# A change to a kernel

A Trainium2 kernel in Tile for eight cores. Each change is traced through the code before it is run; then its result is given, and at the end why.

## The reference

~~~python
import numpy as np
import jax
import jax.numpy as jnp
def _softmax(x, axis=-1):
    return jax.nn.softmax(x, axis=axis)
def _gelu(x):
    return jax.nn.gelu(x, approximate=True)
def _silu(x):
    return jax.nn.silu(x)
def _sigmoid(x):
    return jax.nn.sigmoid(x)
def _layernorm(x, axis=-1, eps=1e-5):
    m = jnp.mean(x, axis=axis, keepdims=True)
    v = jnp.var(x, axis=axis, keepdims=True)
    return (x - m) / jnp.sqrt(v + eps)
def _scatter_add(tgt, idx, src, axis=0):
    return tgt.at[idx].add(src)
def _segment_sum(src, seg, n):
    return jax.ops.segment_sum(src, seg, n)
kernel_name = 'mk_adj_preln_d1_adj_512_4799a3'
def setup_float32(seed: int = 0):
    np.random.seed(seed)
    _w = jnp.asarray
    def _rec_inputs():
        import jax
        import jax.numpy as jnp
        _gk = jax.random.key(0)
        x = -0.0002928 + 1 * jax.random.normal(jax.random.fold_in(_gk, 1), (8192, 512), jnp.float32)
        _a = jax.random.bernoulli(jax.random.fold_in(_gk, 2), 0.000488281, (8192, 8192))
        _a = jnp.logical_or(_a, jnp.swapaxes(_a, -1, -2))
        _a = jnp.logical_or(_a, jnp.eye(8192, dtype=bool))
        _af = _a.astype(jnp.float32)
        _af = _af * jax.random.uniform(jax.random.fold_in(_gk, 3), (8192, 8192), jnp.float32, 0.05, 5.41998)
        adj = _af
        return x, adj
    x, adj = _rec_inputs()
    def _L0_gnn_setup():
        import jax, jax.numpy as jnp
        import numpy as np
        N = 8192
        D = 512
        EPS = 1e-12
        key = jax.random.key(0)
        k1, k2 = jax.random.split(key)
        cur = jax.random.normal(k1, (N, D), dtype=jnp.float32)
        incidence_m = jax.random.normal(k2, (N, N), dtype=jnp.float32)
        return {'cur': cur, 'incidence_m': incidence_m}
    _L0_gnn_all = _L0_gnn_setup()
    _L0_gnn_in = {k: v for k, v in _L0_gnn_all.items() if k in ()}
    del _L0_gnn_all
    return {
        "x": x,
        "adj": adj,
    }
def reference_float32(x, adj):
    import jax
    import jax.numpy as jnp
    def _L0_gnn_ref(cur, incidence_m):
        import jax, jax.numpy as jnp
        import numpy as np
        N = 8192
        D = 512
        EPS = 1e-12
        mask = incidence_m > 0
        head = jax.lax.stop_gradient(mask.astype(incidence_m.dtype))
        head = head / jnp.maximum(jnp.sqrt(jnp.sum(head * head, axis=-1, keepdims=True)), EPS)
        inc = incidence_m + head
        edge_fea = inc @ cur
        edge_degree = jnp.sum(inc, axis=-1, keepdims=True)
        return edge_fea / edge_degree
    h = jnp.maximum(_layernorm(x, axis=-1), 0.0)
    x = x + _L0_gnn_ref(h, adj)
    return x
_drawn_inputs = setup_float32
def setup_float32(seed=0):
    import zlib
    import numpy as np
    out = dict(_drawn_inputs(seed))
    spreads = {}
    factors = {}
    for name, (base, spread) in spreads.items():
        noise = np.random.default_rng([zlib.crc32(name.encode()), seed]).standard_normal(out[name].shape)
        drawn = base * np.exp(spread * noise) if base else spread * noise
        out[name] = jnp.asarray(drawn.astype(out[name].dtype))
    for name, factor in factors.items():
        out[name] = (out[name] * factor).astype(out[name].dtype)
    return out
def setup_inputs():
    return {k: jnp.asarray(v).astype(jnp.bfloat16) for k, v in setup_float32(0).items()}
def reference(**inputs):
    out = reference_float32(**{k: v.astype(jnp.float32) for k, v in inputs.items()})
    return jax.tree.map(lambda v: v.astype(jnp.bfloat16), out)
~~~

## The kernel

This version passes the check below.

~~~python
import concourse.bass as bass
from concourse import mybir
AF = mybir.ActivationFunctionType
ALU = mybir.AluOpType
BF = mybir.dt.bfloat16
F16 = mybir.dt.float16
F32 = mybir.dt.float32
U32 = mybir.dt.uint32
ET = mybir.EngineType
GROUPS = [list(range(8))]
NB = 8
def input_shard_spec():
    return {
        "x": (("core_a", "core_b", "hbm"), None),
        "adj": (("core_a", "core_b", "hbm"), None),
    }
def kernel(tc, ins, outs):
    nc = tc.nc
    x, adj, out = ins["x"], ins["adj"], outs[0]
    adj_v = adj[:, :].rearrange("(b i t) (r q c) -> t b q i r c", b=4, i=32, t=8, r=8, q=4)
    out_v = out[:, :].rearrange("(r p t) d -> t p r d", r=8, p=128)
    with (
        tc.sbuf_pool(name="one", bufs=1) as one,
        tc.sbuf_pool(name="work", bufs=2) as wk,
        tc.psum_pool(name="ps", bufs=2) as pp,
    ):
        nc.scalar.preload_act_table_set("sqrt_and_others")
        xs = one.tile([128, 8, 512], BF, name="xs")
        x_v = x[:, :].rearrange("(p t) d -> p t d", p=128)
        for m in range(4):
            nc.sync.dma_start(out=xs[:, 2 * m:2 * m + 2, :], in_=x_v[:, 2 * m:2 * m + 2, :])
        tiny = one.tile([128, 1], F32, name="tiny")
        nc.vector.memset(tiny[:], -1.1754944e-38)
        epsc = one.tile([128, 1], F32, name="epsc")
        nc.vector.memset(epsc[:], 1e-5)
        half = one.tile([128, 1], F32, name="half")
        nc.vector.memset(half[:], 4096.0)
        Bq = one.tile([128, 128], BF, name="Bq")
        nc.gpsimd.memset(Bq[:], 1.0)
        for q in range(4):
            v = Bq[32 * q:32 * q + 32, :].rearrange("p (b i) -> p b i", b=4)
            nc.gpsimd.affine_select(out=v, in_=v, compare_op=ALU.is_equal, fill=0.0, base=0,
                                    pattern=[[0, 4], [-1, 32]], channel_multiplier=1)
        sel = one.tile([128, 2, 4], F32, name="sel")
        nc.vector.memset(sel[:], 0.0)
        for q in range(4):
            nc.vector.memset(sel[32 * q:32 * q + 32, :, q:q + 1], 1.0)
        Hs = [one.tile([128, 8, 1024], BF, name=f"H{m}") for m in range(4)]
        A, S, RP, DEG, AT, PS, PC = {}, {}, {}, {}, {}, {}, {}
        def load(b):
            A[b] = []
            for i in range(4):
                a = wk.tile([128, 8, 256], BF, name="a", bufs=8)
                for q in range(4):
                    nc.sync.dma_start(out=a[32 * q:32 * q + 32, :, :], in_=adj_v[b, i, q])
                A[b].append(a[:].rearrange("p r c -> p (r c)"))
        def sign(b, i, cnt):
            sg = wk.tile([128, 2048], BF, name="sg", bufs=1)
            nc.scalar.activation(sg[:], A[b][i], AF.Sign, bias=tiny[:], accum_out=cnt[:, i:i + 1])
        def count_cast(b, cnt):
            ch = wk.tile([128, 4], F16, name="ch")
            nc.vector.tensor_copy(out=ch[:], in_=cnt[:])
            return ch
        def count_mm(b, ch):
            pc = pp.tile([128, 4], F32, name="pc", bufs=1)
            nc.tensor.matmul(pc[:], Bq[:], ch[:], start=True, stop=True)
            s = wk.tile([128, 4], F32, name="s")
            nc.scalar.activation(s[:], pc[:], AF.Sqrt, bias=half[:], scale=0.5)
            S[b] = s
        def recip_s(b):
            s = S[b]
            nc.vector.tensor_scalar(out=s[:], in0=s[:], scalar1=1e-12, scalar2=None, op0=ALU.max)
            nc.vector.reciprocal(s[:], s[:])
        def inc_start(b):
            AT[b] = wk.tile([128, 4, 8, 128], U32, name="AT")
            RP[b] = wk.tile([128, 4], F32, name="rp")
        def head(b, i):
            hd = wk.tile([128, 2048], BF, name="hd", bufs=4)
            nc.vector.tensor_scalar(out=hd[:], in0=A[b][i], scalar1=0.0, scalar2=S[b][:, i:i + 1],
                                    op0=ALU.is_gt, op1=ALU.mult)
            return hd
        def add(b, i, hd, on_dve):
            if on_dve:
                nc.vector.tensor_tensor_reduce(out=hd[:], in0=A[b][i], in1=hd[:], scale=1.0, scalar=0.0,
                                               op0=ALU.add, op1=ALU.add, accum_out=RP[b][:, i:i + 1])
            else:
                nc.vector.tensor_tensor(out=hd[:], in0=A[b][i], in1=hd[:], op=ALU.add)
        def rowsum(b, i, hd):
            sg = wk.tile([128, 2048], BF, name="sg", bufs=1)
            nc.scalar.activation(sg[:], hd[:], AF.Copy, accum_out=RP[b][:, i:i + 1])
        def transp(b, i, hd):
            src = hd[:].bitcast(U32).rearrange("p (r c m) -> p m r c", r=8, c=32)
            nc.vector.transpose(out=AT[b][:, :, :, 32 * i:32 * i + 32], in_=src)
        def inc_heads(b):
            inc_start(b)
            hds = [head(b, 0), head(b, 1)]
            for i in range(4):
                add(b, i, hds[i], i == 3)
                if i + 2 < 4:
                    hds.append(head(b, i + 2))
            return hds
        def rowsums(b, hds):
            for i in range(3):
                rowsum(b, i, hds[i])
        def transps(b, hds):
            for i in range(4):
                transp(b, i, hds[i])
        def mm(b, k0, k1):
            if k0 == 0:
                PS[b] = pp.tile([128, 512], F32, name="ps", bufs=3)
            for k in range(k0, k1):
                m, r, e = k // 16, (k // 2) % 8, k % 2
                w = AT[b][:, m, r, :].bitcast(BF).rearrange("p (i e) -> p i e", e=2)
                nc.tensor.matmul(PS[b][:], w[:, :, e], Hs[m][:, r, 512 * e:512 * e + 512],
                                 start=(k == 0), stop=(k == 63))
        def deg_prep(b):
            hl2 = wk.tile([128, 2, 4], BF, name="hl2")
            nc.vector.tensor_copy(out=hl2[:, 0, :], in_=RP[b][:])
            nc.vector.tensor_tensor(out=hl2[:, 1, :], in0=RP[b][:], in1=hl2[:, 0, :], op=ALU.subtract)
            return hl2
        def deg_mm(b, hl2):
            pd = pp.tile([128, 8], F32, name="pd", bufs=1)
            nc.tensor.matmul(pd[:], Bq[:], hl2[:].rearrange("p a b -> p (a b)"), start=True, stop=True)
            return pd
        def deg_fin(b, pd):
            dj = wk.tile([128, 8], F32, name="dj")
            deg = wk.tile([128, 1], F32, name="deg")
            nc.vector.tensor_tensor_reduce(out=dj[:], in0=pd[:], in1=sel[:].rearrange("p a b -> p (a b)"),
                                           scale=1.0, scalar=0.0, op0=ALU.mult, op1=ALU.add, accum_out=deg[:])
            nc.vector.reciprocal(deg[:], deg[:])
            DEG[b] = deg
        def fin(b):
            o = wk.tile([128, 512], BF, name="o")
            nc.vector.scalar_tensor_tensor(out=o[:], in0=PS[b][:], scalar=DEG[b][:], in1=xs[:, b, :],
                                           op0=ALU.mult, op1=ALU.add)
            recv = wk.tile([128, 8, 512], BF, name="recv")
            with tc.collective(replica_groups=GROUPS, sems=1, shared_outs=[recv[:]]) as cc:
                inc = cc.remote_dma_broadcast_einops(recv[:], o[:], remote_sem=cc.sems[0],
                                                     repeat="R p f -> S p R f")
                cc.wait_inc(cc.sems[0], inc, acquire=[recv[:]])
            nc.gpsimd.dma_start(out=out_v[b], in_=recv[:])
        with tc.manual_schedule(engines={ET.PE, ET.DVE, ET.Activation, ET.SP}):
            load(0)
            load(1)
            st = one.tile([128, 8, 6], F32, name="st")
            mv = one.tile([128, 8, 2], F32, name="mv")
            rstd = one.tile([128, 8], F32, name="rstd")
            nmr = one.tile([128, 8], F32, name="nmr")
            cnt0 = wk.tile([128, 4], F32, name="cnt")
            with tc.collective(replica_groups=GROUPS, sems=4, shared_outs=[h[:] for h in Hs]) as cc:
                for m in range(4):
                    hl = one.tile([128, 1024], BF, name=f"hl{m}")
                    for e in range(2):
                        t = 2 * m + e
                        nc.vector.bn_stats(out=st[:, t, :], in_=xs[:, t, :])
                        nc.vector.bn_aggr(out=mv[:, t, :], in_=st[:, t, :])
                    tt = slice(2 * m, 2 * m + 2)
                    nc.scalar.activation(rstd[:, tt], mv[:, tt, 1], AF.Sqrt, bias=epsc[:])
                    nc.vector.reciprocal(rstd[:, tt], rstd[:, tt])
                    nc.vector.scalar_tensor_tensor(out=nmr[:, tt], in0=mv[:, tt, 0], scalar=-1.0, in1=rstd[:, tt],
                                                   op0=ALU.mult, op1=ALU.mult)
                    for e in range(2):
                        t = 2 * m + e
                        nc.scalar.activation(hl[:, 512 * e:512 * e + 512], xs[:, t, :], AF.Relu,
                                             bias=nmr[:, t:t + 1], scale=rstd[:, t:t + 1])
                    inc = cc.remote_dma_broadcast_einops(Hs[m][:], hl[:], remote_sem=cc.sems[m],
                                                         repeat="R p f -> S p R f")
                    cc.wait_inc(cc.sems[m], inc, acquire=[Hs[m][:]])
            for i in range(4):
                sign(0, i, cnt0)
            count_mm(0, count_cast(0, cnt0))
            recip_s(0)
            hds = inc_heads(0)
            transps(0, hds)
            cnt1 = wk.tile([128, 4], F32, name="cnt")
            for i in range(4):
                sign(1, i, cnt1)
            count_mm(1, count_cast(1, cnt1))
            rowsums(0, hds)
            for b in range(NB):
                if b + 2 < NB:
                    load(b + 2)
                ch = None
                if b + 1 < NB:
                    recip_s(b + 1)
                    hds = inc_heads(b + 1)
                    if b + 2 < NB:
                        cnt = wk.tile([128, 4], F32, name="cnt")
                        for i in range(4):
                            sign(b + 2, i, cnt)
                        ch = count_cast(b + 2, cnt)
                    rowsums(b + 1, hds)
                hl2 = deg_prep(b)
                if b > 0:
                    fin(b - 1)
                if b + 1 < NB:
                    transps(b + 1, hds)
                mm(b, 0, 48)
                if ch is not None:
                    count_mm(b + 2, ch)
                mm(b, 48, 56)
                pd = deg_mm(b, hl2)
                mm(b, 56, 64)
                deg_fin(b, pd)
            fin(NB - 1)
~~~

## The check

Each version is built for the chip and then run in the instruction-level simulator with its race detector on. The run must end, and the outputs must be finite and agree with the reference within bounds. A version can fail by a data race, a semaphore race, a deadlock, NaN or inf, wrong values, a read of memory that it has not written, or a refusal by the build. The simulator fills memory that was never written with NaN and refuses most reads of bytes that still belong to an earlier tile. Tile gives a tile its slot at its first write; tiles of one tag take their slots in the order in which the code first writes them, while other ready work may be reordered; a deadlock over slots is found when the kernel is built.

## Change 1, to the kernel above

~~~diff
--- before.py
+++ after.py
@@ -17,8 +17,9 @@
 def kernel(tc, ins, outs):
     nc = tc.nc
     x, adj, out = ins["x"], ins["adj"], outs[0]
-    adj_v = adj[:, :].rearrange("(b i t) (r q c) -> t b q i r c", b=4, i=32, t=8, r=8, q=4)
-    out_v = out[:, :].rearrange("(r p t) d -> t p r d", r=8, p=128)
+    adj_v = adj[:, :].rearrange("(i m c e) (r q f) -> m e q c i r f", i=4, m=4, c=32, e=2, r=8, q=4)
+    out_v = out[:, :].rearrange("(r i m c e) d -> m e i c r d", r=8, i=4, m=4, c=32, e=2)
+    x_v = x[:, :].rearrange("(i m c e) d -> m i c e d", i=4, m=4, c=32, e=2)
     with (
         tc.sbuf_pool(name="one", bufs=1) as one,
         tc.sbuf_pool(name="work", bufs=2) as wk,
@@ -26,9 +27,7 @@
     ):
         nc.scalar.preload_act_table_set("sqrt_and_others")
         xs = one.tile([128, 8, 512], BF, name="xs")
-        x_v = x[:, :].rearrange("(p t) d -> p t d", p=128)
-        for m in range(4):
-            nc.sync.dma_start(out=xs[:, 2 * m:2 * m + 2, :], in_=x_v[:, 2 * m:2 * m + 2, :])
+        A, S, SQ, RP, DEG, AT, PS = {}, {}, {}, {}, {}, {}, {}
         tiny = one.tile([128, 1], F32, name="tiny")
         nc.vector.memset(tiny[:], -1.1754944e-38)
         epsc = one.tile([128, 1], F32, name="epsc")
@@ -45,88 +44,68 @@
         nc.vector.memset(sel[:], 0.0)
         for q in range(4):
             nc.vector.memset(sel[32 * q:32 * q + 32, :, q:q + 1], 1.0)
-        Hs = [one.tile([128, 8, 1024], BF, name=f"H{m}") for m in range(4)]
-        A, S, RP, DEG, AT, PS, PC = {}, {}, {}, {}, {}, {}, {}
-        def load(b):
-            A[b] = []
-            for i in range(4):
-                a = wk.tile([128, 8, 256], BF, name="a", bufs=8)
+        Ht = [one.tile([128, 8, 512], BF, name=f"H{t}") for t in range(8)]
+        def load(b, eng):
+            A[b] = wk.tile([128, 4, 8, 256], BF, name="a", bufs=3)
+            for i in range(4):
                 for q in range(4):
-                    nc.sync.dma_start(out=a[32 * q:32 * q + 32, :, :], in_=adj_v[b, i, q])
-                A[b].append(a[:].rearrange("p r c -> p (r c)"))
+                    eng.dma_start(out=A[b][32 * q:32 * q + 32, i], in_=adj_v[b // 2, b % 2, q, :, i])
+        def flat(b, i):
+            return A[b][:, i].rearrange("p r f -> p (r f)")
+        def junk():
+            return pp.tile([128, 2048], F32, name="junk", bufs=1)
         def sign(b, i, cnt):
-            sg = wk.tile([128, 2048], BF, name="sg", bufs=1)
-            nc.scalar.activation(sg[:], A[b][i], AF.Sign, bias=tiny[:], accum_out=cnt[:, i:i + 1])
-        def count_cast(b, cnt):
+            nc.scalar.activation(junk()[:], flat(b, i), AF.Sign, bias=tiny[:], accum_out=cnt[:, i:i + 1])
+        def count_cast(cnt):
             ch = wk.tile([128, 4], F16, name="ch")
             nc.vector.tensor_copy(out=ch[:], in_=cnt[:])
             return ch
         def count_mm(b, ch):
             pc = pp.tile([128, 4], F32, name="pc", bufs=1)
             nc.tensor.matmul(pc[:], Bq[:], ch[:], start=True, stop=True)
-            s = wk.tile([128, 4], F32, name="s")
-            nc.scalar.activation(s[:], pc[:], AF.Sqrt, bias=half[:], scale=0.5)
-            S[b] = s
+            SQ[b] = wk.tile([128, 4], F32, name="sq", bufs=3)
+            nc.scalar.activation(SQ[b][:], pc[:], AF.Sqrt, bias=half[:], scale=0.5)
         def recip_s(b):
-            s = S[b]
-            nc.vector.tensor_scalar(out=s[:], in0=s[:], scalar1=1e-12, scalar2=None, op0=ALU.max)
-            nc.vector.reciprocal(s[:], s[:])
-        def inc_start(b):
-            AT[b] = wk.tile([128, 4, 8, 128], U32, name="AT")
-            RP[b] = wk.tile([128, 4], F32, name="rp")
-        def head(b, i):
-            hd = wk.tile([128, 2048], BF, name="hd", bufs=4)
-            nc.vector.tensor_scalar(out=hd[:], in0=A[b][i], scalar1=0.0, scalar2=S[b][:, i:i + 1],
-                                    op0=ALU.is_gt, op1=ALU.mult)
-            return hd
-        def add(b, i, hd, on_dve):
-            if on_dve:
-                nc.vector.tensor_tensor_reduce(out=hd[:], in0=A[b][i], in1=hd[:], scale=1.0, scalar=0.0,
-                                               op0=ALU.add, op1=ALU.add, accum_out=RP[b][:, i:i + 1])
-            else:
-                nc.vector.tensor_tensor(out=hd[:], in0=A[b][i], in1=hd[:], op=ALU.add)
-        def rowsum(b, i, hd):
-            sg = wk.tile([128, 2048], BF, name="sg", bufs=1)
-            nc.scalar.activation(sg[:], hd[:], AF.Copy, accum_out=RP[b][:, i:i + 1])
-        def transp(b, i, hd):
-            src = hd[:].bitcast(U32).rearrange("p (r c m) -> p m r c", r=8, c=32)
-            nc.vector.transpose(out=AT[b][:, :, :, 32 * i:32 * i + 32], in_=src)
-        def inc_heads(b):
-            inc_start(b)
-            hds = [head(b, 0), head(b, 1)]
-            for i in range(4):
-                add(b, i, hds[i], i == 3)
-                if i + 2 < 4:
-                    hds.append(head(b, i + 2))
-            return hds
-        def rowsums(b, hds):
-            for i in range(3):
-                rowsum(b, i, hds[i])
-        def transps(b, hds):
-            for i in range(4):
-                transp(b, i, hds[i])
-        def mm(b, k0, k1):
-            if k0 == 0:
+            S[b] = wk.tile([128, 4], F32, name="s", bufs=3)
+            nc.vector.tensor_scalar(out=S[b][:], in0=SQ[b][:], scalar1=1e-12, scalar2=None, op0=ALU.max)
+            nc.vector.reciprocal(S[b][:], S[b][:])
+        def asum(b, i):
+            if i == 0:
+                RP[b] = wk.tile([128, 4], F32, name="rp", bufs=3)
+            nc.scalar.activation(junk()[:], flat(b, i), AF.Copy, accum_out=RP[b][:, i:i + 1])
+        def piece(b, m):
+            hd = wk.tile([128, 4, 8, 64], BF, name="hd", bufs=3)
+            for i in range(4):
+                nc.vector.tensor_scalar(out=hd[:, i], in0=A[b][:, i, :, 64 * m:64 * m + 64], scalar1=0.0,
+                                        scalar2=S[b][:, i:i + 1], op0=ALU.is_gt, op1=ALU.mult)
+            nc.vector.tensor_tensor(out=hd[:], in0=A[b][:, :, :, 64 * m:64 * m + 64], in1=hd[:], op=ALU.add)
+            AT[b, m] = wk.tile([128, 8, 128], U32, name="AT", bufs=9)
+            nc.vector.transpose(out=AT[b, m][:].rearrange("p r (i c) -> p i r c", i=4), in_=hd[:].bitcast(U32))
+        def mm(b, m, e):
+            if m == 0 and e == 0:
                 PS[b] = pp.tile([128, 512], F32, name="ps", bufs=3)
-            for k in range(k0, k1):
-                m, r, e = k // 16, (k // 2) % 8, k % 2
-                w = AT[b][:, m, r, :].bitcast(BF).rearrange("p (i e) -> p i e", e=2)
-                nc.tensor.matmul(PS[b][:], w[:, :, e], Hs[m][:, r, 512 * e:512 * e + 512],
-                                 start=(k == 0), stop=(k == 63))
+            for r in range(8):
+                w = AT[b, m][:, r, :].bitcast(BF).rearrange("p (i e) -> p i e", e=2)
+                nc.tensor.matmul(PS[b][:], w[:, :, e], Ht[2 * m + e][:, r, :],
+                                 start=(m + e + r == 0), stop=(m == 3 and e == 1 and r == 7))
         def deg_prep(b):
             hl2 = wk.tile([128, 2, 4], BF, name="hl2")
             nc.vector.tensor_copy(out=hl2[:, 0, :], in_=RP[b][:])
             nc.vector.tensor_tensor(out=hl2[:, 1, :], in0=RP[b][:], in1=hl2[:, 0, :], op=ALU.subtract)
             return hl2
         def deg_mm(b, hl2):
-            pd = pp.tile([128, 8], F32, name="pd", bufs=1)
-            nc.tensor.matmul(pd[:], Bq[:], hl2[:].rearrange("p a b -> p (a b)"), start=True, stop=True)
+            pd = pp.tile([128, 2, 4], F32, name="pd", bufs=1)
+            nc.tensor.matmul(pd[:].rearrange("p a b -> p (a b)"), Bq[:], hl2[:].rearrange("p a b -> p (a b)"),
+                             start=True, stop=True)
             return pd
         def deg_fin(b, pd):
-            dj = wk.tile([128, 8], F32, name="dj")
+            dj = wk.tile([128, 2, 4], F32, name="dj")
+            d1 = wk.tile([128, 1], F32, name="d1")
             deg = wk.tile([128, 1], F32, name="deg")
-            nc.vector.tensor_tensor_reduce(out=dj[:], in0=pd[:], in1=sel[:].rearrange("p a b -> p (a b)"),
-                                           scale=1.0, scalar=0.0, op0=ALU.mult, op1=ALU.add, accum_out=deg[:])
+            nc.vector.tensor_tensor_reduce(out=dj[:, 0, :], in0=SQ[b][:], in1=sel[:, 0, :],
+                                           scale=1.0, scalar=0.0, op0=ALU.mult, op1=ALU.add, accum_out=d1[:])
+            nc.vector.tensor_tensor_reduce(out=dj[:], in0=pd[:], in1=sel[:],
+                                           scale=1.0, scalar=d1[:], op0=ALU.mult, op1=ALU.add, accum_out=deg[:])
             nc.vector.reciprocal(deg[:], deg[:])
             DEG[b] = deg
         def fin(b):
@@ -138,68 +117,94 @@
                 inc = cc.remote_dma_broadcast_einops(recv[:], o[:], remote_sem=cc.sems[0],
                                                      repeat="R p f -> S p R f")
                 cc.wait_inc(cc.sems[0], inc, acquire=[recv[:]])
-            nc.gpsimd.dma_start(out=out_v[b], in_=recv[:])
+            for i in range(4):
+                nc.gpsimd.dma_start(out=out_v[b // 2, b % 2, i], in_=recv[32 * i:32 * i + 32])
         with tc.manual_schedule(engines={ET.PE, ET.DVE, ET.Activation, ET.SP}):
-            load(0)
-            load(1)
+            for m in range(0, 4, 2):
+                for i in range(4):
+                    nc.sync.dma_start(
+                        out=xs[32 * i:32 * i + 32, 2 * m:2 * m + 4, :].rearrange("c (m e) d -> c m (e d)", m=2),
+                        in_=x_v[m:m + 2, i].rearrange("m c e d -> c m (e d)"))
+            load(0, nc.sync)
+            load(1, nc.sync)
             st = one.tile([128, 8, 6], F32, name="st")
             mv = one.tile([128, 8, 2], F32, name="mv")
             rstd = one.tile([128, 8], F32, name="rstd")
-            nmr = one.tile([128, 8], F32, name="nmr")
+            hl = wk.tile([128, 8, 512], BF, name="recv")
             cnt0 = wk.tile([128, 4], F32, name="cnt")
-            with tc.collective(replica_groups=GROUPS, sems=4, shared_outs=[h[:] for h in Hs]) as cc:
+            with tc.collective(replica_groups=GROUPS, sems=8, shared_outs=[h[:] for h in Ht]) as cc:
                 for m in range(4):
-                    hl = one.tile([128, 1024], BF, name=f"hl{m}")
-                    for e in range(2):
-                        t = 2 * m + e
+                    for t in (2 * m, 2 * m + 1):
                         nc.vector.bn_stats(out=st[:, t, :], in_=xs[:, t, :])
                         nc.vector.bn_aggr(out=mv[:, t, :], in_=st[:, t, :])
                     tt = slice(2 * m, 2 * m + 2)
                     nc.scalar.activation(rstd[:, tt], mv[:, tt, 1], AF.Sqrt, bias=epsc[:])
                     nc.vector.reciprocal(rstd[:, tt], rstd[:, tt])
-                    nc.vector.scalar_tensor_tensor(out=nmr[:, tt], in0=mv[:, tt, 0], scalar=-1.0, in1=rstd[:, tt],
-                                                   op0=ALU.mult, op1=ALU.mult)
-                    for e in range(2):
-                        t = 2 * m + e
-                        nc.scalar.activation(hl[:, 512 * e:512 * e + 512], xs[:, t, :], AF.Relu,
-                                             bias=nmr[:, t:t + 1], scale=rstd[:, t:t + 1])
-                    inc = cc.remote_dma_broadcast_einops(Hs[m][:], hl[:], remote_sem=cc.sems[m],
-                                                         repeat="R p f -> S p R f")
-                    cc.wait_inc(cc.sems[m], inc, acquire=[Hs[m][:]])
+                    for t in (2 * m, 2 * m + 1):
+                        nc.vector.tensor_scalar(out=hl[:, t, :], in0=xs[:, t, :], scalar1=mv[:, t, 0:1],
+                                                scalar2=rstd[:, t:t + 1], op0=ALU.subtract, op1=ALU.mult)
+                        nc.vector.tensor_scalar(out=hl[:, t, :], in0=hl[:, t, :], scalar1=0.0, scalar2=None,
+                                                op0=ALU.max)
+                        inc = cc.remote_dma_broadcast_einops(Ht[t][:], hl[:, t, :], remote_sem=cc.sems[t],
+                                                             repeat="R p f -> S p R f")
+                        cc.wait_inc(cc.sems[t], inc, acquire=[Ht[t][:]])
             for i in range(4):
                 sign(0, i, cnt0)
-            count_mm(0, count_cast(0, cnt0))
+            count_mm(0, count_cast(cnt0))
             recip_s(0)
-            hds = inc_heads(0)
-            transps(0, hds)
             cnt1 = wk.tile([128, 4], F32, name="cnt")
             for i in range(4):
                 sign(1, i, cnt1)
-            count_mm(1, count_cast(1, cnt1))
-            rowsums(0, hds)
-            for b in range(NB):
+            load(2, nc.scalar)
+            piece(0, 0)
+            piece(0, 1)
+            count_mm(1, count_cast(cnt1))
+            recip_s(1)
+            for m, b in ((0, 1), (1, 1), (2, 0), (2, 1), (3, 0), (3, 1)):
+                piece(b, m)
+            hl20 = hl21 = None
+            for i in range(4):
+                asum(0, i)
+            for i in range(4):
+                asum(1, i)
+            cnt2 = wk.tile([128, 4], F32, name="cnt")
+            for i in range(4):
+                sign(2, i, cnt2)
+            ch2 = count_cast(cnt2)
+            hl20 = deg_prep(0)
+            hl21 = deg_prep(1)
+            for m in range(4):
+                for e in range(2):
+                    for b in range(2):
+                        mm(b, m, e)
+                        if m == 3 and e == 0:
+                            deg_fin(b, deg_mm(b, hl20 if b == 0 else hl21))
+            count_mm(2, ch2)
+            recip_s(2)
+            load(3, nc.sync)
+            for b in range(2, NB):
                 if b + 2 < NB:
-                    load(b + 2)
-                ch = None
+                    load(b + 2, nc.sync)
+                for i in range(4):
+                    asum(b, i)
+                cnt = None
                 if b + 1 < NB:
-                    recip_s(b + 1)
-                    hds = inc_heads(b + 1)
-                    if b + 2 < NB:
-                        cnt = wk.tile([128, 4], F32, name="cnt")
-                        for i in range(4):
-                            sign(b + 2, i, cnt)
-                        ch = count_cast(b + 2, cnt)
-                    rowsums(b + 1, hds)
+                    cnt = wk.tile([128, 4], F32, name="cnt")
+                    for i in range(4):
+                        sign(b + 1, i, cnt)
+                for m in range(4):
+                    piece(b, m)
+                if b == 2:
+                    fin(0)
+                fin(b - 1)
                 hl2 = deg_prep(b)
-                if b > 0:
-                    fin(b - 1)
-                if b + 1 < NB:
-                    transps(b + 1, hds)
-                mm(b, 0, 48)
-                if ch is not None:
-                    count_mm(b + 2, ch)
-                mm(b, 48, 56)
-                pd = deg_mm(b, hl2)
-                mm(b, 56, 64)
-                deg_fin(b, pd)
+                ch = count_cast(cnt) if cnt is not None else None
+                for m in range(4):
+                    mm(b, m, 0)
+                    if m == 3 and ch is not None:
+                        count_mm(b + 1, ch)
+                        recip_s(b + 1)
+                    if m == 3:
+                        deg_fin(b, deg_mm(b, hl2))
+                    mm(b, m, 1)
             fin(NB - 1)
~~~

### Trace

1. The hunks in the diff's order.
- Views: `adj_v`, `out_v` and `x_v` move to `(i m c e)` rows; the early `xs` loads go.
- Tiles: `Ht`, eight [128,8,512] BF, replaces `Hs`; tag `a` becomes [128,4,8,256] with bufs=3; tag `sg` goes.
- `junk()`, new PSUM tag: [128,2048] F32, bufs=1, written by `sign` and `asum`.
- `SQ` (tag `sq`), `S` and `rp` each get bufs=3.
- `piece` replaces head/add/transp; `hd` bufs=3, `AT` [128,8,128] U32 bufs=9.
- `mm` takes (b, m, e); `pd` becomes 3-D; `deg_fin` adds `d1` from `SQ`.
- `fin` stores through four DMAs per block.
- Main body: `xs` loads move inside; `hl` takes tag `recv`; eight semaphores; blocks 0 and 1 interleave; the loop starts at 2.

2. Views. For adj, 1024 local rows = 4·4·32·2 and 8192 columns = 8·4·256. `adj_v[b // 2, b % 2, q, :, i]` leaves [32,8,256], equal to `A[b][32 * q:32 * q + 32, i]`. Row i·256+m·64+c·2+e of x lands on partition 32i+c, slot t=2m+e of `xs`: the two m values give slots 2m..2m+3, which `(m e)` splits correctly. `out_v[..., i]` gives [32,8,512] for `recv[32 * i:32 * i + 32]`. Shapes agree.

3. Does the contraction still pair the same indices? In `piece`, `hd` viewed as U32 is [128,4,8,32]: partition 32q+c, then i, r, word. The 32×32 transpose puts word w on partition 32q+w and c last, so `AT[p, r, 32i+c]` holds columns f=64m+2w+e. `Ht[2 * m + e][:, r, :]` has on partition 32q+w rank r's row q·256+m·64+2w+e. The adj column is r·1024+q·256+f, which is the same number. Output partition 32i+c matches `xs[:, b, :]`. Values are right here.

4. Degree. Does the row sum lose the head by summing A instead of A+head? `asum` sums `A`; the head adds count/sqrt(count)=sqrt(count), and that is `SQ`. `sel[:, 0, :]` is one on quadrant q at column q, so partition 32i+c gets column i of `SQ` as `d1`. The second reduction starts at `scalar=d1[:]` and adds the high and low halves of `pd`. Count is 4096+sum/2, as before. The identity closes the question, apart from bf16 rounding of the heads, which is small. One operand, `pd`, is in PSUM and one in SBUF, so the one-PSUM-input limit is kept.

5. `SQ` lifetime. `recip_s` now writes a separate `S[b]`, so `deg_fin` reads an unclamped `SQ` that still exists. With three slots, `SQ[0]`, `SQ[1]`, `SQ[2]` are live before `deg_fin(0)`; `SQ[3]` comes at b=2, after block 0's read. No slot cycle.

6. Slots of `a`: blocks 0, 1, 2 fill three. `load(3)` is written after every reader of `A[0]`, namely `sign`, `asum` and `piece`. At b=2 `load(4)` follows all readers of `A[1]`; at b=3 `load(5)` follows `asum(2)` and `piece(2,*)`. At b=5 `load(7)` follows block 4. No wait goes forward.

7. Slots of `AT`: eight pieces of blocks 0 and 1 take eight of nine. At b=2, `piece(2,0)` takes the ninth; `piece(2,1)` waits for an `AT` whose matmuls were issued earlier on PE. Those matmuls need `Ht` and pieces already queued, and `deg_fin(0)` sits on DVE before these pieces. No cycle. `hd` is local to DVE.

8. PS slots: blocks 0, 1, 2 hold three; `mm(3,0,0)` reuses block 0's, read by `fin(0)` at b=2. `fin(1)` also runs at b=2. In order. Block 0 and 1 accumulate in different slots, hence their `start` flags do not clear each other provided each tile owns a bank.

9. PSUM space follows, since `junk` is large. Per partition PSUM has 8 banks of 2048 bytes, 16384 bytes in all, by the Trainium skill's PSUM page. Tags in `pp`:
- `junk`: 2048·4 = 8192 bytes, bufs=1, 4 banks.
- `ps`: 512·4 = 2048 bytes, bufs=3, 3 banks.
- `pc`: 4·4 = 16 bytes, bufs=1, padded to one bank.
- `pd`: 8·4 = 32 bytes, bufs=1, padded to one bank.
Sum: 4+3+1+1 = 9 banks, 18432 bytes, against 8 banks. Before the change it was 3+1+1 = 5, so the passing code gives no conflict with this count.

10. Can any of the four tags overlap? Names differ, so each tag has its own slots; a PSUM tile is padded to a bank and two live tiles do not share one. Unpadded the bytes would be 8192+6144+16+32 = 14384 and would fit, but padding is the rule for PSUM tiles in this pool. Nor does lifetime help: `pp` stays open for the whole kernel, and all four tags reserve their `bufs`. Nothing in the diff cuts `ps` to two slots or joins `pc` with `pd`. The excess is one bank.

11. SBUF: `xs` 8 KiB, `Ht` 64, `a` 48, `hd` 12, `AT` 36, `recv` 16, `o` 2, together 186 KiB plus small tiles, below about 208 KiB usable. Space there is no trouble.

12. Remaining accesses. `hl` on tag `recv` is written by DVE and broadcast per t before a later `recv` reuses it. `load(2, nc.scalar)` is issued on the Activation queue into a free third slot. `Sign` and `Copy` write F32 to PSUM, a 4-byte dtype; 2048 elements is under the 4K PSUM free-dimension limit of the Trainium skill's ScalarE page.

13. Weighing: index maps, degree and slot orders close. The PSUM demand of nine banks is independent of schedule and is met while slots are placed, before any simulation. The forecast is a refusal by the build for lack of PSUM space.

Verdict before the run: the build refuses it (chance of passing: 5 in 100).

### Result

The version was refused by the build.

~~~text
ValueError: Not enough space for pool "ps" with 18 kb per partition, max_allocated=0 in MemoryType.PSUM. There was 8 banks left
Pool allocated at kernel.py:32
~~~

## Trying a fix

Step 9 of the trace found this fault. The message's 18 kb is that step's 18432 bytes for pool `ps`, nine banks against the "8 banks left"; the new `junk` tag brought four of them. The repair must free one bank; tag `ps` can give one, since `fin(0)` and `fin(1)` precede `mm(2, 0, 0)`.

~~~diff
--- before.py
+++ after.py
@@ -84,5 +84,5 @@
         def mm(b, m, e):
             if m == 0 and e == 0:
-                PS[b] = pp.tile([128, 512], F32, name="ps", bufs=3)
+                PS[b] = pp.tile([128, 512], F32, name="ps", bufs=2)
             for r in range(8):
                 w = AT[b, m][:, r, :].bitcast(BF).rearrange("p (i e) -> p i e", e=2)
~~~

The pool now needs 4+2+1+1 = 8 banks, exactly what is left. Blocks 0 and 1 hold both `ps` slots; `PS[2]` waits for `fin(0)` and `PS[3]` for `fin(1)`, both written before `mm(2, 0, 0)`, and later each `fin(b - 1)` precedes `mm(b, 0, 0)`. No wait points forward. What remains is what the refusal hid: `scalar=d1[:]` in the reduction, or a `Sign` output over four banks. A pass is likely. Chance of passing: 80 in 100.

The patched version passed the check.

The run confirms that eight banks fit and that two `ps` slots bring no cycle, race or wrong value; the patched version was not run on a chip. The patch cures the fault for the check, and `junk` stays in PSUM. It gives up a spare accumulator: `mm(2, 0, 0)` can no longer start before `fin(0)` has read block 0. Letting `pc` and `pd` share a slot is another place, which no run tested.

## Why change 1 failed

The rule that decides the case is that a PSUM tile is padded to whole banks and every tag keeps its own `bufs` slots while the pool is open. The bank size and count come from the Trainium skill's PSUM page. Before the change the scratch output of `Sign` and `Copy` lay in SBUF under tag `sg`, so three `ps` slots fitted with room to spare.

On a chip. The build refuses this version, so no program exists and nothing reaches a chip.

The trace in hindsight. Right cause: steps 9 and 10 decided it. Step 5 is false where it says "`SQ[0]`, `SQ[1]`, `SQ[2]` are live before `deg_fin(0)`": `count_mm(2, ch2)` is written after the interleaved loop that runs `deg_fin` for both blocks, so at that point only `SQ[0]` and `SQ[1]` are written. Its no-cycle finding still holds. No step rested on left-out lines. The patched version, with one slot fewer for `ps`, agrees with steps 2 to 4 on index maps and the degree, and with steps 6 and 7 that the slots of `a` and `AT` do not deadlock.

To carry over. When a change adds a PSUM tag, widens one or raises its `bufs`, round the largest tile of each tag up to whole 2 KiB banks, multiply by its `bufs`, and compare the sum over all PSUM pools open together with 8; adding raw bytes (14384 here) hides the overflow.
